# A change to a kernel

A Trainium2 kernel in raw Bass. Each change is traced through the code before it is run; then its result is given, and at the end why.

## The inputs

From the reference program:

~~~python
kernel_name = 'mk_vit_tower_d4_tok_img768_r4_b3973d'
~~~

The reference program's inputs, by name, type and shape:

~~~text
x: float32 [16, 3, 96, 96]
L0_tok_W: float32 [192, 768]
L0_tok_b: float32 [192]
L0_tok_pos: float32 [1, 36, 192]
L0_attn_W_attn: float32 [192, 576]
L0_attn_b_attn: float32 [576]
L0_attn_W_proj: float32 [192, 192]
L0_attn_b_proj: float32 [192]
L0_ffn_router_w: float32 [192, 8]
L0_ffn_router_b: float32 [8]
L0_ffn_w1: float32 [8, 192, 512]
L0_ffn_w2: float32 [8, 192, 512]
L0_ffn_w3: float32 [8, 512, 192]
L1_attn_qkv_w: float32 [576, 192]
L1_attn_proj_w: float32 [192, 192]
L1_attn_proj_b: float32 [192]
L1_ffn_qkv_w: float32 [192, 2304]
L1_ffn_qkv_b: float32 [2304]
L1_ffn_q_norm_w: float32 [64]
L1_ffn_q_norm_b: float32 [64]
L1_ffn_k_norm_w: float32 [64]
L1_ffn_k_norm_b: float32 [64]
L1_ffn_wg_w: float32 [192, 10]
L1_ffn_wg0_w: float32 [192, 2]
L1_ffn_wg1_w: float32 [192, 2]
L1_ffn_proj_w: float32 [768, 192]
L1_ffn_proj_b: float32 [192]
L2_attn_gamma: float32 [192]
L2_attn_beta: float32 [192]
L2_attn_w_qkv: float32 [192, 2304]
L2_attn_w_out: float32 [768, 192]
L2_attn_b_out: float32 [192]
L2_ffn_w_router: float32 [8, 192]
L2_ffn_expert_bias: float32 [8]
L2_ffn_Wg: float32 [8, 384, 192]
L2_ffn_Wu: float32 [8, 384, 192]
L2_ffn_Wd: float32 [8, 192, 384]
L2_ffn_sg: float32 [384, 192]
L2_ffn_su: float32 [384, 192]
L2_ffn_sd: float32 [192, 384]
L3_attn_Wq: float32 [192, 192]
L3_attn_bq: float32 [192]
L3_attn_Wk: float32 [192, 192]
L3_attn_bk: float32 [192]
L3_attn_Wv: float32 [192, 192]
L3_attn_bv: float32 [192]
L3_attn_Wo: float32 [192, 192]
L3_attn_bo: float32 [192]
L3_ffn_router_w: float32 [16, 192]
L3_ffn_w1: float32 [192, 3072]
L3_ffn_w2: float32 [3072, 192]
~~~

## The kernel

This version passes the check below. Parts that the changes do not touch are left out, as marked.

~~~python
from contextlib import ExitStack
import numpy as np
import concourse.bass as bass
from concourse import mybir
ALU = mybir.AluOpType
ACT = mybir.ActivationFunctionType
F32 = mybir.dt.float32
BF16 = mybir.dt.bfloat16
X = mybir.AxisListType.X
B, N, C = 16, 36, 192
NC_ = 2
CR = (128, C - 128)
CB = (CR[0], CR[1] + 1)
TP = 96
NG = B * N // TP
TAU = 3
HB = 8
HN = HB * N
NB = N // TAU
TOKF = 768 // 128
VW = 64
EPS = 1e-5
FEPS = float(np.finfo(np.float32).eps)
class Attn:
    def __init__(self, name, heads_of_group, dim, slot, stride, token_major, rope=False, qk_norm=False,
                 mask=None, gated=False, double_ln=False):
        self.name, self.hg, self.dim, self.slot, self.stride = name, heads_of_group, dim, slot, stride
        self.ng = 12 // heads_of_group
        self.fq = heads_of_group * dim
        self.fv = heads_of_group * slot
        self.rows = heads_of_group * stride
        self.tm, self.rope, self.qk_norm = token_major, rope, qk_norm
        self.mask, self.gated, self.double_ln = mask, gated, double_ln
        self.v0 = self.ng * 2 * self.fq
        self.width = self.v0 + self.ng * self.fv
# ... lines 36 to 42 stand in the diff
        return u % self.ng, u // self.ng
class Moe:
    def __init__(self, name, slots, chunks, up, act, experts, topk, owner, lag):
        self.name, self.slots, self.chunks, self.up, self.act = name, slots, chunks, up, act
        self.experts, self.topk, self.owner, self.lag = experts, topk, owner, lag
        self.gated = {"l0f": 7, "l2f": 11, "l3f": 17}[name]
        self.rings = 1 if name == "l0f" else 2
        self.bank = 0 if up else 2
        self.per = chunks * 2
        self.units = slots * self.per
# ... lines 53 to 73 left out
        u, before = self.at(i), self.at(i - 1) if i else 0
        return i == 0 or (self.expert(u), self.unit(u)[1]) != (self.expert(before), self.unit(before)[1])
A0 = Attn("l0a", 3, 16, 32, N, True, rope=True, mask="causal")
# ... lines 77 to 79 left out
ATTNS = [A0, A1, A2, A3]
# ... lines 81 to 84 left out
MOES = [M0, M2, M3]
A0.then, A1.then, A2.then, A3.then = M0, None, M2, M3
UNIT0 = {a.name: sum(x.units for x in ATTNS[:i]) for i, a in enumerate(ATTNS)}
TM0 = {A0.name: 0, A1.name: A0.units}
# ... lines 89 to 94 left out
RING = 2
PARTS = 9
# ... lines 97 to 100 left out
PADDED = [A0, A1, A3]
# ... lines 102 to 106 left out
CONSTS = ["ident", "posb", "bias0", "mh", "rope", "masks", "bias", "gb", "qn", "ebias", "wr0", "wr1", "wr2", "wr3", "sel"]
# ... lines 108 to 126 left out
def bass_vit_tower(nc, t, out):
    with ExitStack() as ctx:
# ... lines 129 to 132 left out
        PS = ctx.enter_context(nc.psum_tensor("PS", [128, 8, 512], F32))
        PSF = PS[:, :, :].rearrange("p b n -> p (b n)")
# ... lines 135 to 139 left out
        H = sb("H", [TP, NG, C])
        XN = sb("XN", [TP, NG, 256])
        XT = sb("XT", [128, NC_, B * N])
        ACC = sb("ACC", [128, NG, C])
# ... lines 144 to 152 left out
        cst = sb("cst", [128, 128])
        mh = sb("mh", [128, 6])
        nhalf = sb("nhalf", [128, 16])
        tri = sb("tri", [128, 16, 16])
        rope = sb("rope", [TP, 2, TAU, 96])
        masks = sb("masks", [108, 2, N])
# ... lines 159 to 161 left out
        qn = sb("qn", [128, 4])
        qs = sb("qs", [128, 4])
# ... lines 164 to 173 left out
        RD = [sb(f"RD{r}", [128, 4 * C]) for r in range(RING)]
        ACCB = MIX[0:TP, 4 * HN:4 * HN + NG * C // 2].bitcast(BF16).rearrange("p (g f) -> p g f", g=NG)
        SG = [MIX[:, r * HN:(r + 1) * HN] for r in range(2)]
        T2 = ACC[0:TP, 0:4, :].rearrange("p g f -> p (g f)")
        sm = sb("sm", [128, 4, HB])
        ssq = sb("ssq", [TP, 3, 12])
# ... lines 180 to 191 left out
        DW = [sb("DW0", [128, 4, 2 * C], F32R)]
# ... lines 193 to 195 left out
        with ExitStack() as place:
            def sb1(name, shape, dt=F32):
                return place.enter_context(nc.sbuf_tensor(name, shape, dt))
            QB = [sb1(f"QB{r}", [128, HB, 128]) for r in range(2)]
            KS = [sb1(f"KS{r}", [128, HN]) for r in range(2)]
            VS = sb1("VS", [128, HB, 768])
            ES = [sb1(f"ES{r}", [128, HN]) for r in range(2)]
            PN = [sb1(f"PN{r}", [128, HB, VW]) for r in range(2)]
            PT = [sb1(f"PT{r}", [128, 512]) for r in range(2)]
            TX = [sb1(f"TX{r}", [TP, TAU * 256]) for r in range(2)]
# ... lines 206 to 211 left out
        def weight(m, e, j):
            if m is M2:
                flat = wqkv["l1f"][:, :, :].rearrange("p c f -> p (c f)")
            elif e < 6:
# ... lines 216 to 219 left out
        def picks(m, e):
            c = e if m.experts == 8 else 8 + e
            return selr[:, c:c + 1].to_broadcast([128, 128])
# ... lines 223 to 227 left out
        DW.append(sb("DW1", [128, 4, 2 * C], F32R))
        AH = [sb(f"AH{r}", [128, HN], F32R) for r in range(PARTS)]
        AL = [sb(f"AL{r}", [128, HN], F32R) for r in range(PARTS)]
        S = {n: sem(n) for n in (
            "in_first", "in_const", "gu_in0", "gu_in1", "dn_in0", "dn_in1", "out_written", "h_out",
            "centred", "patch_summed", "pads",
            "ln_stats", "ln_rstd", "ln_normed", "ln_turned", "xt0_ready", "xt1_ready", "xv0_ready", "xv1_ready",
            "x_high", "x1_high", "x1_low", "x_split",
            "tm_ready", "tm_square", "tm_taken", "tm_sum", "tm_rstd", "tm_done", "qk_ready", "q_sb", "q1_sb", "k_sb", "v_ready", "v_sb",
            "s_ready", "s_taken", "e_ready", "p_sb", "pt_ready", "pt_sb", "o_ready", "o_sb", "y_ready",
            "bias_added", "y_taken", "qk_pads",
            "logits", "gates_made", "gates_in", "r_shift", "r_tanh", "r_half", "r_square", "r_exp",
            "g_ready", "sg_ready", "a_ready", "am_ready", "ah_hi", "ah_lo", "w3_done",
            "gu_hi", "gu_lo", "dn_hi", "dn_lo",
            "comb_made", "ct_ready", "ct_sb", "cb_ready", "cb_sb0", "cb_sb1", "f_sb", "ysum_ready",
            "grid_ready", "grid_sb", "grid_s", "grid_e", "grid_o", "grid_turned", "grid_osb",
            "dve_step", "pool_step",
# ... lines 245 to 252 left out
        FIRST = CONSTS.index("bias0") + 1
        consts = [(dst[tuple(slice(None) for _ in dst.shape)], t[n]) for dst, n in zip(
            [cst, posb, bias[:, 0, :], mh, rope, masks, bias[:, 1:, :], gb, qn, ebias, *wr, sel], CONSTS)]
        def xt_copy(copy, c, j, grid):
            k, cols = CR[c], slice(HN * j, HN * (j + 1))
            if grid:
                for tau in range(TAU):
                    o = XT[0:k, c, cols].rearrange("k (s b m t) -> k t b s m", s=3, b=HB, t=TAU)[:, tau]
                    i = PS[0:k, 4 + 2 * j + c, tau * TP:(tau + 1) * TP].rearrange("k (b s m) -> k b s m", b=HB, s=3)
# ... lines 262 to 268 left out
        def xv_half(c, j, rows):
            return XV[0:rows, c, :].rearrange("k (b n) -> k b n", b=B)[:, HB * j:HB * (j + 1), 0:N]
# ... lines 271 to 275 left out
        def q_views(a, u, h):
            q = QB[u % 2][0:a.fq, :, h * a.stride:h * a.stride + N]
            if a.tm:
                return (q.rearrange("f b (n t) -> f b n t", t=TAU),
                        PS[0:a.fq, 0, 0:HN].rearrange("f (t b n) -> f b n t", t=TAU, b=HB))
            return q, PS[0:a.fq, 0, 0:HN].rearrange("f (b n) -> f b n", b=HB)
        block = ctx.enter_context(nc.Block())
        def tile(ap2, j, tau, width=TP):
            return ap2[:, HN * j + tau:HN * (j + 1):TAU]
        @block.sync
        def _(sp):
# ... lines 287 to 289 left out
            def qkv(a):
                for c in range(NC_):
                    sp.dma_start(wqkv[a.name][0:CB[c], c, :], t[f"wqkv_{a.name}_{c}"]).then_inc(in_att[a.name], 16)
# ... lines 293 to 315 left out
            for c in range(NC_):
                sp.dma_start(wg[0:CB[c], c, :], t[f"wg_{c}"]).then_inc(in_att["grid"], 16)
# ... lines 318 to 327 left out
            for hh in range(2):
                for par in range(2):
                    sp.dma_start(GH[N * hh:N * (hh + 1), par], GP[VW * par:VW * par + N, hh]).then_inc(S["gates_in"], 16)
            sp.wait_ge(S["v_ready"], V0["l2a"])
            sp.wait_ge(S["tm_ready"], TM0["l1f"] + A1.units)
# ... lines 333 to 349 left out
        def _(pe):
            mm, tr = nc.tensor.matmul, nc.tensor.transpose
# ... lines 352 to 369 left out
            def router(i, e, stage, j):
                wait_xt(stage, j)
                if j == 0:
                    pe.wait_ge(S["x_split"], 2 * MOES.index(STAGES[stage][1]) + 1)
# ... lines 374 to 379 left out
            def moe(m, stage):
                u0, mi = MU0[m.name], MOES.index(m)
# ... lines 382 to 426 left out
                def down(i):
                    u = m.at(i)
                    s, j, ch = m.unit(u)
                    I = u0 + i
# ... lines 431 to 436 left out
                    W, hi, lo = DW[s % RING][:, ch], AH[I % PARTS][:, :], AL[I % PARTS][:, :]
# ... lines 438 to 443 left out
                    mm(FB(j, 1), both, lo, start=False, stop=final).then_inc(S["w3_done"], 1)
                def by_tokens(j):
                    f1, f2 = summed(m, j, 0), summed(m, j, 1)
# ... lines 447 to 475 left out
            def attention(a, stage):
                u0 = UNIT0[a.name]
                W, P2 = wqkv[a.name], wp[a.name]
                def gate_logits():
                    wait_xv(a, 1)
                    for i in range(HB):
                        for c in range(NC_):
                            last = mm(PS[:, 0, i * GRP:(i + 1) * GRP], XV[0:CB[c], c, 2 * i * VW:2 * (i + 1) * VW],
                                      wr[1][0:CB[c], c, :], start=(c == 0), stop=(c == NC_ - 1))
                    last.then_inc(S["logits"], 1)
                def token_major(u):
                    g, j = a.unit(u)
                    if u >= 1:
                        if a.qk_norm:
                            pe.wait_ge(S["tm_taken"], u)
                        else:
                            pe.wait_ge(S["tm_done"], TM0[a.name] + u)
                    if g == 0:
                        wait_xt(stage, j)
                    for tau in range(TAU):
                        for c in range(NC_):
                            last = mm(PSF[0:TP, 1024 + tau * 2 * a.fq:1024 + (tau + 1) * 2 * a.fq],
                                      tile(XT[0:CB[c], c, 0:B * N], j, tau),
                                      W[0:CB[c], c, g * 2 * a.fq:(g + 1) * 2 * a.fq],
                                      start=(c == 0), stop=(c == NC_ - 1))
                    last.then_inc(S["tm_ready"], 1)
                def qk(u):
                    g, j = a.unit(u)
                    U = u0 + u
                    if a.tm:
                        pe.wait_ge(S["tm_done"], TM0[a.name] + u + 1)
                    if a.gated and u == 0:
                        pe.wait_ge(S["r_shift"], 2)
# ... lines 509 to 523 stand in the diff
                                last = tr(PS[0:a.fq, k, tau * TP:(tau + 1) * TP],
                                          TX[u % 2][:, (2 * tau + k) * a.fq:(2 * tau + k + 1) * a.fq],
                                          cst[0:TP, 0:TP])
                        else:
                            for c in range(NC_):
                                off = (2 * g + k) * a.fq
                                last = mm(PS[0:a.fq, k, 0:HN].rearrange("f (b n) -> f b n", b=HB), W[0:CB[c], c, off:off + a.fq],
                                          xv_half(c, j, CB[c]), start=(c == 0), stop=(c == NC_ - 1))
                    last.then_inc(S["qk_ready"], 1)
                def values(j, p):
                    pair, part = 4 * j + p // a.vparts, p % a.vparts
                    wait_xv(a, j)
                    if p >= 2:
                        pe.wait_ge(S["v_sb"], V0[a.name] + j * a.vpieces + p - 1)
                    for c in range(NC_):
                        last = mm(PS[:, 4 + 2 * j + p % 2, 0:384], XV[0:CB[c], c, 2 * pair * VW:2 * (pair + 1) * VW],
                                  W[0:CB[c], c, a.v0 + 384 * part:a.v0 + 384 * (part + 1)],
                                  start=(c == 0), stop=(c == NC_ - 1))
                    last.then_inc(S["v_ready"], 1)
                def scores(u):
# ... lines 544 to 558 stand in the diff
                    last.then_inc(S["s_ready"], 1)
                def turn_probs(u):
                    U = u0 + u
                    pe.wait_ge(S["p_sb"], U + 1)
                    if u >= 1:
                        pe.wait_ge(S["pt_sb"], U)
                    for i in range(HB // 2):
                        last = tr(PS[:, 4, i * 128:i * 128 + a.rows], PN[u % 2][0:a.rows, 2 * i:2 * i + 2, :],
                                  cst[0:a.rows, 0:a.rows])
                    last.then_inc(S["pt_ready"], 1)
                def mix(u):
                    U = u0 + u
                    pe.wait_ge(S["pt_sb"], U + 1)
                    if u == 0:
                        pe.wait_ge(S["v_sb"], V0[a.name] + 2 * a.vpieces)
# ... lines 574 to 576 left out
                    for b in range(HB):
                        i, r = b // 2, VW * (b % 2)
                        for h in range(a.hg):
                            last = mm(OB[a.slot * h:a.slot * (h + 1), b % 2, i * N:(i + 1) * N],
# ... lines 581 to 584 left out
                def output(tiles, groups):
                    for t6 in tiles:
                        for g in groups:
                            last = mm(Y(t6), tile(OT[0:a.fv, g * B * N:(g + 1) * B * N], t6 // TAU, t6 % TAU), P2[:, g, :],
                                      start=(g == 0 and t6 % TAU != 1), stop=(g == a.ng - 1), skip_group_check=True)
# ... lines 590 to 592 left out
                pe.wait_ge(S["in_const"], 16 * (len(consts) - FIRST))
                if a.gated:
                    pe.wait_ge(S["centred"], 1)
                for i in range(a.units + lag + 4):
# ... lines 597 to 615 left out
                    if i == a.first_out:
                        pe.wait_ge(S["o_sb"], u0 + a.ng)
                        if a.qk_norm:
                            pe.wait_ge(S["tm_taken"], a.units)
                        elif a.tm:
                            pe.wait_ge(S["tm_done"], TM0[a.name] + a.units)
                        output(range(TAU), range(a.ng)).then_inc(S["y_ready"], 1)
                    late = i - lag - a.units
                    if late == 2:
                        pe.wait_ge(S["o_sb"], u0 + a.units - 2)
# ... lines 626 to 628 left out
                pe.wait_ge(S["s_taken"], u0 + a.units)
                turn(stage + 1, 0)
                pe.wait_ge(S["o_sb"], u0 + a.units)
# ... lines 632 to 675 left out
            pe.wait_ge(S["in_first"], 16 * FIRST)
# ... lines 677 to 685 left out
        def _(act):
            activation = nc.scalar.activation
            def evac_xt(k, kind, a, j):
# ... lines 689 to 695 left out
                if kind == "attn":
                    copy(xv_half(0, j, 128).rearrange("k b (m t) -> k t b m", t=TAU),
                         PS[:, 4 + 2 * j, 0:HN].rearrange("k (t b m) -> k t b m", t=TAU, b=HB)).then_inc(S["xv0_ready"], 1)
# ... lines 699 to 710 left out
            def up_high(m, s, part):
# ... lines 712 to 716 left out
                activation(WH[r][:, part, 0:m.width], RG[r][:, part, 0:m.width], ACT.Copy).then_inc(S["gu_hi"], 1)
            def down_high(m, s):
# ... lines 719 to 722 left out
                activation(DW[r][:, 0:m.chunks, 0:C], RD[r][:, 0:m.chunks * C].rearrange("p (k f) -> p k f", f=C),
                           ACT.Copy).then_inc(S["dn_hi"], 1)
            def moe(m, k):
                u0, mi = MU0[m.name], MOES.index(m)
                def gate(u):
# ... lines 728 to 733 left out
                    else:
                        if u >= 12 * m.rings:
                            act.wait_ge(S["ah_lo"], u0 + m.place(u - 12 * m.rings) + 1)
                        activation(af(m, u), PS[:, m.bank + u % 2, 0:HN], m.act).then_inc(S["a_ready"], 1)
                def high(i):
# ... lines 739 to 741 left out
                    else:
                        act.wait_ge(S["a_ready"], u0 + u + 1)
                    if I >= PARTS:
                        act.wait_ge(S["w3_done"], I - PARTS + 1)
                    activation(AH[I % PARTS][:, :], af(m, u), ACT.Copy).then_inc(S["ah_hi"], 1)
                def weights_turned():
                    act.wait_ge(S["ct_ready"], mi + 1)
                    e2 = 2 * m.experts
                    activation(CT[0:e2, :].rearrange("p (j n) -> p j n", j=2), PS[0:e2, 4:7:2, 0:HN],
                               ACT.Copy).then_inc(S["ct_sb"], 1)
                def spread(e):
                    act.wait_ge(S["cb_ready"], 16 * mi + 2 * e + 1)
                    activation(weight(m, e, 0), PS[:, 6, 0:HN], ACT.Copy).then_inc(cb_sb[0], 1)
# ... lines 755 to 778 left out
                for j in range(2):
                    act.wait_ge(S["w3_done"], u0 + m.half_end(j))
                    for part in range(2):
                        activation(summed(m, j, part), FB(j, part), ACT.Copy).then_inc(S["f_sb"], 1)
            def router_tanh(i, w):
                act.wait_ge(S["r_shift"], i + 1)
                activation(rl[0:TP, 1, 0:w], rl[0:TP, 0, 0:w], ACT.Tanh, scale=1.0 / 16).then_inc(S["r_tanh"], 1)
            def router_squares(i, w):
# ... lines 787 to 789 left out
                activation(x, x, ACT.Square, bias=nhalf[0:TP, 0:1]).then_inc(S["r_square"], 1)
                act.wait_ge(S["r_square"], n + 1)
                activation(x, x, ACT.Square, scale=4.0).then_inc(S["r_square"], 1)
# ... lines 793 to 797 left out
            def attention(a, stage):
                u0 = UNIT0[a.name]
                def keys(u):
                    U = u0 + u
                    act.wait_ge(S["qk_ready"], U + 1)
                    if U >= 2:
                        act.wait_ge(S["s_ready"], U - 1)
                    if a.tm:
                        o = KS[u % 2][0:a.fq, :].rearrange("f (p t) -> f t p", t=TAU)
                        i = PS[0:a.fq, 1, 0:HN].rearrange("f (t p) -> f t p", t=TAU)
                    else:
# ... lines 809 to 825 stand in the diff
                        activation(o, i, ACT.Copy).then_inc(S["k_sb"], 1)
                def queries(u):
                    U = u0 + u
                    if u == 0:
                        act.wait_ge(S["pads"], PADDED.index(a) + 1)
# ... lines 831 to 841 stand in the diff
                    o = 384 * (p % a.vparts)
                    activation(VS[:, 4 * j + p // a.vparts, o:o + 384], PS[:, 4 + 2 * j + p % 2, 0:384],
                               ACT.Copy).then_inc(S["v_sb"], 1)
                def exps(u):
                    U = u0 + u
# ... lines 847 to 849 left out
                def probs_turned(u):
                    U = u0 + u
# ... lines 852 to 855 left out
                    activation(view(PT[u % 2][:, :]), view(PS[:, 4, :]), ACT.Copy).then_inc(S["pt_sb"], 1)
                def outs(u):
                    U = u0 + u
# ... lines 859 to 861 left out
                    activation(OT[0:a.fv, o:o + HN].rearrange("f (i r n) -> f r i n", i=4, r=2),
                               OB[0:a.fv, :, :].rearrange("f r (i n) -> f r i n", i=4), ACT.Copy).then_inc(S["o_sb"], 1)
                def square(u):
                    n = u + 1
                    act.wait_ge(S["tm_ready"], TM0[a.name] + n)
                    if u >= 1:
                        act.wait_ge(S["tm_sum"], u)
                    activation(T2[:, :], PSF[0:TP, 1024:1024 + TAU * 256], ACT.Square).then_inc(S["tm_square"], 1)
                    act.wait_ge(S["qk_ready"], u0 + u - 1)
                    activation(TX[u % 2][:, :], PSF[0:TP, 1024:1024 + TAU * 256], ACT.Copy).then_inc(S["tm_taken"], 1)
                lag = 1 if a.tm else 0
                for i in range(a.units + lag + 4):
                    if a.qk_norm and i < a.units:
                        square(i)
                    if i == 0:
                        for p in range(a.vpieces):
# ... lines 878 to 880 left out
                            if a.gated and p == 7:
                                router_exp(1, HB * GRP, 128)
                    for p in pieces(a, i):
                        vals(1, p)
                    if 0 <= i - lag < a.units:
                        keys(i - lag)
                        if a.tm:
# ... lines 888 to 894 left out
                    if a.then and 4 <= i < 6:
                        up_high(a.then, 0, i - 4)
                    if a.then and i == 6:
                        down_high(a.then, 0)
# ... lines 899 to 908 stand in the diff
                e = sg1[:, 1, 0:108]
                activation(e, e, ACT.Exp, scale=0.25).then_inc(S["grid_e"], 1)
            def grid_attention(stage):
                for i in range(0, NG):
# ... lines 913 to 915 left out
                    activation(GQ[:, i * 576:(i + 1) * 576].rearrange("p (n w) -> p n w", n=2),
                               PS[0:TP, 2 * (i % 2):2 * (i % 2) + 2, 0:288], ACT.Copy).then_inc(S["grid_sb"], 1)
                    if i == NG - 2:
                        exponential(0)
                for j in range(2):
                    for g in range(TAU * j, TAU * (j + 1)):
                        act.wait_ge(S["grid_turned"], g + 1)
                        activation(GT[:, 3 * g * TP:3 * (g + 1) * TP], PS[0:64, 4 + g % 2, 0:3 * TP],
                                   ACT.Copy).then_inc(S["grid_osb"], 1)
                    if j == 0:
                        exponential(1)
            for n, (dst, src) in enumerate(consts):
                nc.scalar.dma_start(dst, src).then_inc(S["in_first" if n < FIRST else "in_const"], 16)
            y = 0
            for i, (kind, arg) in enumerate(STAGES):
                if kind == "moe":
                    moe(arg, i)
                    continue
                y += 1
                if arg is A3:
                    clear_pairs()
                evac_xt(i, kind, arg, 0)
                if kind == "attn":
                    act.wait_ge(S["in_const"], 16 * (len(consts) - FIRST))
# ... lines 940 to 943 left out
        def _(dve):
            V = nc.vector
            count = [0]
            def link(ins):
                count[0] += 1
                ins.then_inc(S["dve_step"], 1)
                dve.wait_ge(S["dve_step"], count[0])
            def statistics(n, src, j):
# ... lines 952 to 958 left out
                V.tensor_scalar(var[:, TAU * j:TAU * (j + 1)], mv[:, TAU * j:TAU * (j + 1), 1], EPS, None,
                                ALU.add).then_inc(S["ln_stats"], 1)
            def normalised(n, src, j):
                dve.wait_ge(S["ln_rstd"], n + 1)
                for g in range(TAU * j, TAU * (j + 1)):
                    last = V.tensor_scalar(XN[:, g, 0:C], src[:, g, 0:C], mv[:, g, 0:1], rstd[:, g:g + 1],
                                           ALU.subtract, ALU.mult)
                return last
            def evac_xt(k, kind, a, j):
                def copy(o, i):
                    if kind == "attn" and a.double_ln:
                        return V.tensor_scalar(o, i, gb[0:64, 1:2], gb[0:64, 3:4], ALU.mult, ALU.add)
# ... lines 971 to 973 left out
                if kind == "attn":
                    dve.wait_ge(S["xt1_ready"], 2 * k + j + 1)
                    V.tensor_copy(xv_half(1, j, CB[1]), XT[0:CB[1], 1, HN * j:HN * (j + 1)].rearrange("k (b n) -> k b n", b=HB)
                                  ).then_inc(S["xv1_ready"], 1)
            def layer_norm(k, j, parts=(0, 1, 2)):
# ... lines 979 to 987 left out
                if double and 1 in parts:
                    link(normalised(n, H, j))
                n, src = (n + 1, XN) if double else (n, H)
                if 1 in parts:
# ... lines 992 to 1002 stand in the diff
                r = s % RING
                dve.wait_ge(S["gu_hi"], 2 * slot_index(m, s) + part + 1)
                V.tensor_tensor(WL[r][:, part, 0:m.width], RG[r][:, part, 0:m.width],
                                WH[r][:, part, 0:m.width].bitcast(F32), ALU.subtract).then_inc(S["gu_lo"], 1)
            def down_low(m, s):
                r = s % RING
                dve.wait_ge(S["dn_hi"], slot_index(m, s) + 1)
                raw, W = RD[r][:, 0:m.chunks * C].rearrange("p (k f) -> p k f", f=C), DW[r][:, 0:m.chunks, :]
                V.tensor_tensor(W[:, :, 256:384], raw[:, :, 0:128], W[:, :, 0:128].bitcast(F32), ALU.subtract)
                V.tensor_tensor(W[:, :, C:256], raw[:, :, 128:C], W[:, :, 128:C].bitcast(F32),
                                ALU.subtract).then_inc(S["dn_lo"], 1)
            def split_x(m, j):
                mi, cols = MOES.index(m), slice(HN * j, HN * (j + 1))
# ... lines 1016 to 1021 left out
            def softmax(rows, w, parts, logits, add=None):
                G = w[0]
                view = lambda k, o, n: rl[0:rows, k, 0:G * w[1]].rearrange("p (g e) -> p g e", g=G)[:, :, o:o + n]
                for n_, (o, n) in enumerate(parts):
                    link(V.tensor_reduce(rs[0:rows, n_, 0:G], logits[:, :, o:o + n], X, ALU.max))
                    last = V.tensor_tensor(view(0, o, n), logits[:, :, o:o + n],
                                           rs[0:rows, n_, 0:G].unsqueeze(2).to_broadcast([rows, G, n]), ALU.subtract)
                return last, view
            def normalise(rows, w, parts, view, r):
                dve.wait_ge(S["r_exp"], r + 1)
                G = w[0]
# ... lines 1033 to 1084 left out
            def router_mask(m, view, chosen):
                mask = view(3, 0, m.experts)
# ... lines 1087 to 1089 left out
                if m is M0:
                    V.tensor_scalar(CB2[:, :, 0:m.experts], mask, -1.0e38, None, ALU.is_lt).then_inc(S["comb_made"], 1)
# ... lines 1092 to 1120 left out
            def moe(m, k):
                u0, mi = MU0[m.name], MOES.index(m)
                def product(u):
                    U = u0 + u
                    dve.wait_ge(S["sg_ready"], SG0[m.name] + u + 1)
                    if u >= 12 * m.rings:
                        dve.wait_ge(S["ah_lo"], u0 + m.place(u - 12 * m.rings) + 1)
                    V.tensor_tensor(af(m, u), SG[u % 2][:, :], PS[:, 2 + u % 2, 0:HN], ALU.mult).then_inc(S["a_ready"], 1)
                def weigh(i):
                    u = m.at(i)
                    dve.wait_ge(S["a_ready"], u0 + u + 1)
                    dve.wait_ge(S["cb_ready"], 16 * mi + m.run(i) + 1)
                    V.tensor_tensor(af(m, u), af(m, u), PS[:, m.run(i) % 2, 0:HN], ALU.mult).then_inc(S["am_ready"], 1)
# ... lines 1134 to 1180 left out
            def stream(k, j):
# ... lines 1182 to 1190 left out
                elif kind == "moe":
                    dve.wait_ge(S["ysum_ready"], 2 * MOES.index(a) + j + 1)
# ... lines 1193 to 1208 left out
                else:
# ... lines 1210 to 1213 left out
                    V.tensor_tensor(flat, PS[0:TP, 2 - 2 * j, 0:2 * C], flat, ALU.add)
                    last = V.tensor_tensor(H[:, g + 2, :], Y(g + 2), H[:, g + 2, :], ALU.add)
# ... lines 1216 to 1220 left out
            def gates(a):
                dve.wait_ge(S["logits"], 2)
                logits = PS[:, 0, 0:HB * GRP].rearrange("p (g e) -> p g e", g=HB)
                parts = [(0, 10), (10, 2), (12, 2)]
                last, view = softmax(128, (HB, GRP), parts, logits)
                last.then_inc(S["r_shift"], 1)
                normalise(128, (HB, GRP), parts, view, 1)
                p, m10 = view(2, 0, 10), view(3, 0, 10)
                top_mask(m10, p, 128, HB, 10, 2)
                link(V.tensor_tensor(m10, m10, p, ALU.mult))
                tot = rs[:, 0, 0:HB]
                link(V.tensor_reduce(tot, m10, X, ALU.add))
# ... lines 1233 to 1235 left out
                link(V.tensor_scalar(w0, w0, 4.0, None, ALU.mult))
                link(V.tensor_tensor(tot, tot, view(2, 10, 2)[:, :, 1], ALU.mult))
                link(V.tensor_tensor(m10, m10, tot.unsqueeze(2).to_broadcast([128, HB, 10]), ALU.mult))
                sh = view(2, 12, 2)
                link(V.tensor_tensor(sh, sh, w0[:, :, 0:1].to_broadcast([128, HB, 2]), ALU.mult))
                for hh in range(2):
                    V.tensor_copy(GP[:, hh, 0, :], sh[:, :, hh])
                    last = V.tensor_copy(GP[:, hh, 1:6, :].rearrange("p g b -> p b g"), m10[:, :, hh:10:2])
# ... lines 1244 to 1270 stand in the diff
                    V.tensor_scalar(ssq[:, 1, :], ssq[:, 0, :], 1.0 / 64, EPS, ALU.mult, ALU.add).then_inc(S["tm_sum"], 1)
# ... lines 1272 to 1285 stand in the diff
                    last.then_inc(S["q_sb"], 1)
                def shift(u):
                    U = u0 + u
                    dve.wait_ge(S["s_ready"], U + 1)
                    if U >= 2:
                        dve.wait_ge(S["p_sb"], U - 1)
# ... lines 1292 to 1298 stand in the diff
                    link(V.tensor_reduce(mx, s, X, ALU.max))
                    V.tensor_tensor(e, s, mx.unsqueeze(2).to_broadcast([a.rows, HB, N]),
                                    ALU.subtract).then_inc(S["s_taken"], 1)
                def norm(u):
                    U = u0 + u
                    dve.wait_ge(S["e_ready"], U + 1)
                    e = ES[u % 2][0:a.rows, :].rearrange("p (b k) -> p b k", b=HB)
                    tot, inv = sm[0:a.rows, 1, :], sm[0:a.rows, 2, :]
                    link(V.tensor_reduce(tot, e, X, ALU.add))
                    link(V.reciprocal(inv, tot))
                    if a.gated:
# ... lines 1310 to 1313 left out
                        link(V.tensor_tensor(pairs, pairs, GH[:, :, g, 4 * j:4 * (j + 1)], ALU.mult))
                    if u == 0 and a in PADDED:
                        dve.wait_ge(S["pads"], PADDED.index(a) + 1)
                    if U >= 2:
                        dve.wait_ge(S["pt_ready"], U - 1)
                    V.tensor_tensor(PN[u % 2][0:a.rows, :, 0:N], e, inv.unsqueeze(2).to_broadcast([a.rows, HB, N]),
                                    ALU.mult).then_inc(S["p_sb"], 1)
                lag = 1 if a.tm else 0
# ... lines 1322 to 1335 stand in the diff
                        norm(i - lag - 2)
                    if a.then and 5 <= i < 7:
                        up_low(a.then, 0, i - 5)
                    if a.then and i == 7:
                        down_low(a.then, 0)
                    if 0 <= i - a.first_out - 1 < 3:
                        layer_norm(stage + 1, 0, (i - a.first_out - 1,))
            def grid_attention():
                qkv = GQ.rearrange("p (j k f) -> p j k f", j=2, k=3)
                for j in range(2):
                    dve.wait_ge(S["grid_sb"], 3 * j + 3)
                    prod, q, k = grid_product(j)
                    link(V.tensor_tensor(prod.rearrange("p (q k f) -> p q k f", q=3, k=3), q, k, ALU.mult))
                    sc = sg1[:, 0, 0:108]
                    link(V.tensor_reduce(sc, prod.rearrange("p (s d) -> p s d", d=16), X, ALU.add))
# ... lines 1351 to 1354 left out
                    V.tensor_tensor(e3, s3, mx.unsqueeze(3).to_broadcast([TP, 3, 12, 3]),
                                    ALU.subtract).then_inc(S["grid_s"], 1)
                    dve.wait_ge(S["grid_e"], j + 1)
                    link(V.tensor_reduce(mx, e3, X, ALU.add))
                    link(V.reciprocal(mx, mx))
                    link(V.tensor_tensor(e3, e3, mx.unsqueeze(3).to_broadcast([TP, 3, 12, 3]), ALU.mult))
# ... lines 1361 to 1363 left out
                    for ki in range(3):
                        v = qkv[:, j, ki, 2 * C:3 * C].rearrange("p (n d) -> p n d", n=12)
                        w = p4[:, :, ki, :].unsqueeze(3).to_broadcast([TP, 3, 12, 16])
                        vv = v.unsqueeze(1).to_broadcast([TP, 3, 12, 16])
                        link(V.tensor_tensor(o if ki == 0 else tmp, w, vv, ALU.mult))
                        if ki:
                            last = V.tensor_tensor(o, o, tmp, ALU.add)
# ... lines 1371 to 1378 left out
            dve.wait_ge(S["in_first"], 16 * FIRST)
            for i, (kind, arg) in enumerate(STAGES):
                if i == 0 or STAGES[i - 1][0] != "attn":
                    layer_norm(i, 0)
                second_half_in(i)
# ... lines 1384 to 1395 stand in the diff
            for j in range(2):
                stream(len(STAGES), j)
        @block.gpsimd
        def _(pool):
            G = nc.gpsimd
            count = [0]
            def link(ins):
                count[0] += 1
                ins.then_inc(S["pool_step"], 1)
                pool.wait_ge(S["pool_step"], count[0])
            G.memset(nhalf[:, :], -0.5)
            link(G.memset(tri[:, :, :], 1.0))
            link(G.affine_select(out=tri[:, :, :], in_=tri[:, :, :], compare_op=ALU.is_gt, fill=0.0, base=0,
                                 pattern=[[1, 16], [-1, 16]], channel_multiplier=0))
            def pads(a):
# ... lines 1411 to 1416 stand in the diff
                if arg is A0 or arg is A1:
                    pads(arg)
                for j in range(2):
                    for second in range(2 if double else 1):
                        pool.wait_ge(S["ln_stats"], n + 1)
                        r = rstd[:, TAU * j:TAU * (j + 1)]
                        G.tensor_tensor(r, var[:, TAU * j:TAU * (j + 1)], nhalf[0:TP, 0:TAU], ALU.pow).then_inc(S["ln_rstd"], 1)
                        n += 1
                if arg is A3:
                    pads(arg)
                if arg is A0:
                    pool.wait_ge(S["in_const"], 16 * (len(consts) - FIRST))
                if kind != "moe":
                    pool.wait_ge(S["ln_normed"], 2 * i + 2)
                    G.tensor_tensor(H[:, :, :], H[:, :, :], bias[:, 1 + y, :].unsqueeze(1).to_broadcast([TP, NG, C]),
                                    ALU.add).then_inc(S["bias_added"], 1)
                    y += 1
                elif arg.up:
                    mi, u0 = MOES.index(arg), MU0[arg.name]
                    for n_ in range(arg.units):
                        u = arg.at(n_)
                        if not arg.weighted(u):
                            continue
                        j, e = arg.unit(u)[1], arg.expert(u)
                        pool.wait_ge(S["a_ready"], u0 + u + 1)
                        pool.wait_ge(cb_sb[j], 8 * mi + e + 1)
                        G.tensor_tensor(af(arg, u), af(arg, u), weight(arg, e, j), ALU.mult).then_inc(S["am_ready"], 1)
                if kind == "attn" and arg.qk_norm:
                    for u in range(arg.units):
                        pool.wait_ge(S["tm_sum"], u + 1)
                        G.tensor_tensor(ssq[:, 2, :], ssq[:, 1, :], nhalf[0:TP, 0:12], ALU.pow).then_inc(S["tm_rstd"], 1)
def layouts(a):
# ... lines 1449 to 1518 left out
    mh = z(128, 6)
# ... lines 1520 to 1530 left out
    t["rope"] = np.stack([np.tile(w[tok], (1, 1, 6)) for w in (cos, sin)], axis=1)
# ... lines 1532 to 1534 left out
    t["masks"] = np.stack([np.tile(w, (3, 1)) for w in (causal, band)], axis=1)
# ... lines 1536 to 1548 left out
~~~

## The check

Each version is built for the chip and then run in the instruction-level simulator with its race detector on. The run must end, and the outputs must be finite and agree with the reference within bounds. A version can fail by a data race, a semaphore race, a deadlock, NaN or inf, wrong values, a read of memory that it has not written, or a refusal by the build. The simulator fills memory that was never written with NaN and refuses most reads of bytes that still belong to an earlier tile. The race detector takes semaphore waits and drains, with what follows from them, as order. Queue order serves between TensorE's matmuls and transposes, except in the row-tile case below; on another engine it does not order a compute instruction's write after an earlier compute instruction's read, whatever the distance. It also counts as data races, when nothing orders them, two engines on one PSUM bank and 32-partition quadrant, reads included; two matmuls from different row tiles of one tiling mode into one bank and quadrant; and two Pool instructions in which different Q7 cores both read or both write the same 16 partitions, the cores being counted from each operand's start partition. A wait on an engine's compute instruction covers its earlier compute instructions. Most reads of SBUF or PSUM bytes last written under another tensor's name are refused, padding included.

## Change 1, to the kernel above

~~~diff
--- before.py
+++ after.py
@@ -36,7 +36,7 @@
         self.vparts = self.ng * self.fv // 384
         self.vpieces = 4 * self.vparts
         self.units = 2 * self.ng
-        self.paired = dim == 16 and not token_major
+        self.paired = dim == 16
         self.lag = 1 if token_major else 0
         self.first_out = max(self.ng + self.lag + 4, self.units + 1 if token_major else 0)
     def unit(self, u):
@@ -509,15 +509,24 @@
                     if u >= 1:
                         pe.wait_ge(S["q_sb"], U)
                         pe.wait_ge(S["k_sb"], U)
-                        if a.paired:
+                        if a.paired and not a.tm:
                             pe.wait_ge(S["q1_sb"], u)
                     for k in range(2):
-                        if a.paired:
+                        if a.paired and a.tm:
+                            for tau in range(TAU):
+                                for r in range(2):
+                                    o = (2 * tau + k) * VW
+                                    last = mm(PS[VW * r:VW * (r + 1), k, tau * TP // 2:(tau + 1) * TP // 2].rearrange("f (i m) -> f i m", m=NB),
+                                              TX[u % 2][:, o:o + VW],
+                                              cst[0:TP, 0:TP].rearrange("p (i r m) -> p r i m", r=2, m=NB)[:, r],
+                                              start=True, stop=True)
+                        elif a.paired:
+                            wide = VW if k == 0 else a.fq
                             for r in range(2):
                                 for c in range(NC_):
                                     off = (2 * g + k) * a.fq
-                                    last = mm(PS[VW * r:VW * r + a.fq, k, 0:HN // 2].rearrange("f (b n) -> f b n", n=N),
-                                              W[0:CB[c], c, off:off + a.fq], xv_half(c, j, CB[c])[:, r:HB:2, :],
+                                    last = mm(PS[VW * r:VW * r + wide, k, 0:HN // 2].rearrange("f (b n) -> f b n", n=N),
+                                              W[0:CB[c], c, off:off + wide], xv_half(c, j, CB[c])[:, r:HB:2, :],
                                               start=(c == 0), stop=(c == NC_ - 1))
                         elif a.tm:
                             for tau in range(TAU):
@@ -544,15 +553,19 @@
                     U = u0 + u
                     pe.wait_ge(S["q_sb"], U + 1)
                     pe.wait_ge(S["k_sb"], U + 1)
-                    if a.paired:
+                    if a.paired and not a.tm:
                         pe.wait_ge(S["q1_sb"], u + 1)
                     if u == 0:
                         pe.wait_ge(S["v_sb"], V0[a.name] + a.vpieces)
                     if u >= 1:
                         pe.wait_ge(S["s_taken"], U)
+                    masked = a is A0
+                    if masked:
+                        mm(PS[0:a.rows, 5, 0:HN], cst[0:a.rows, 0:a.rows],
+                           masks[:, 0, :].unsqueeze(1).to_broadcast([a.rows, HB, N]), start=True, stop=False, skip_group_check=True)
                     for i in range(HB // 2 if a.paired else 0):
                         last = mm(PS[0:a.rows, 5, 2 * i * N:2 * (i + 1) * N], QB[u % 2][0:VW + a.fq, i, 0:a.rows],
-                                  KS[u % 2][0:VW + a.fq, 2 * i * N:2 * (i + 1) * N], start=True, stop=True)
+                                  KS[u % 2][0:VW + a.fq, 2 * i * N:2 * (i + 1) * N], start=not masked, stop=True, skip_group_check=masked)
                     for b in range(0 if a.paired else HB):
                         last = mm(PS[0:a.rows, 5, b * N:(b + 1) * N], QB[u % 2][0:a.fq, b, 0:a.rows],
                                   KS[u % 2][0:a.fq, b * N:(b + 1) * N], start=True, stop=True)
@@ -809,17 +822,21 @@
                         o, i = KS[u % 2][0:a.fq, :], PS[0:a.fq, 1, 0:HN]
                     if a.paired:
                         if u == 0:
-                            act.wait_ge(S["qk_pads"], 1)
+                            act.wait_ge(S["qk_pads"], PADDED.index(a) // 2 + 1)
                         for r in range(2):
                             rows = slice(VW * r, VW * r + a.fq)
+                            if a.tm:
+                                o = KS[u % 2][rows, :].rearrange("f (i r m t) -> f r t i m", r=2, m=NB, t=TAU)[:, r]
+                                last = activation(o, PS[rows, 1, 0:HN // 2].rearrange("f (t i m) -> f t i m", t=TAU, m=NB), ACT.Copy)
+                                continue
                             last = activation(KS[u % 2][rows, :].rearrange("f (i r n) -> f i r n", r=2, n=N)[:, :, r],
                                               PS[rows, 1, 0:HN // 2].rearrange("f (i n) -> f i n", n=N), ACT.Copy)
                         last.then_inc(S["k_sb"], 1)
-                        for h in range(a.hg):
-                            last = activation(QB[u % 2][rows, 0:HB // 2, h * N:(h + 1) * N],
-                                              PS[rows, 0, 0:HN // 2].rearrange("f (i n) -> f i n", n=N), ACT.Copy,
-                                              scale=mh[rows, h:h + 1])
-                        last.then_inc(S["q1_sb"], 1)
+                        if not a.tm:
+                            rows, h = VW + a.fq, a.hg - 1
+                            activation(QB[u % 2][0:rows, 0:HB // 2, h * N:(h + 1) * N],
+                                       PS[0:rows, 0, 0:HN // 2].rearrange("f (i n) -> f i n", n=N), ACT.Copy,
+                                       scale=mh[0:rows, h:h + 1]).then_inc(S["q1_sb"], 1)
                     elif a.qk_norm:
                         activation(o, i, ACT.Identity, bias=qn[:, 3:4], scale=qn[:, 2:3]).then_inc(S["k_sb"], 1)
                     else:
@@ -831,11 +848,14 @@
                     if U >= 2:
                         act.wait_ge(S["s_ready"], U - 1)
                     for h in range(a.hg):
-                        o, i = q_views(a, u, h)
                         if a.qk_norm:
+                            o, i = q_views(a, u, h)
                             last = activation(o, i, ACT.Identity, bias=qs[:, 2 * h + 1:2 * h + 2], scale=qs[:, 2 * h:2 * h + 1])
                         else:
-                            last = activation(o, i, ACT.Copy, scale=mh[0:a.fq, h:h + 1])
+                            rows = VW + a.fq
+                            o = QB[u % 2][0:rows, 0:HB // 2, h * N:(h + 1) * N].rearrange("f i (m t) -> f t i m", t=TAU)
+                            last = activation(o, PS[0:rows, 0, 0:HN // 2].rearrange("f (t i m) -> f t i m", t=TAU, m=NB), ACT.Copy,
+                                              scale=mh[0:rows, h:h + 1])
                     last.then_inc(S["q_sb"], 1)
                 def vals(j, p):
                     act.wait_ge(S["v_ready"], V0[a.name] + j * a.vpieces + p + 1)
@@ -899,10 +919,9 @@
                     if a is A0 and i == 7:
                         activation(selr[:, :], sel[:, 0:24], ACT.Copy)
             def clear_pairs():
-                zero = nhalf[:, 0:1].to_broadcast([128, 4 * 128])
+                zero = nhalf[:, 0:1].to_broadcast([128, HN])
                 for r in range(2):
-                    activation(QB[r][:, 0:HB // 2, :].rearrange("p i n -> p (i n)"), zero, ACT.Copy, scale=0.0)
-                    last = activation(KS[r][:, :], zero[:, 0:HN], ACT.Copy, scale=0.0)
+                    last = activation(KS[r][:, :], zero, ACT.Copy, scale=0.0)
                 last.then_inc(S["qk_pads"], 1)
             def exponential(j):
                 act.wait_ge(S["grid_s"], j + 1)
@@ -992,11 +1011,36 @@
                     statistics(n, src, j)
                 if 2 in parts:
                     normalised(n, src, j).then_inc(S["ln_normed"], 1)
+            def rotate(a, u):
+                u0, f2 = UNIT0[a.name], TAU * 2 * a.fq
+                src, t2 = PSF[0:TP, 1024:1024 + f2], T2[:, 0:f2]
+                if u == 0:
+                    dve.wait_ge(S["qk_pads"], 1)
+                if u >= 2:
+                    dve.wait_ge(S["qk_ready"], u0 + u - 1)
+                dve.wait_ge(S["tm_ready"], TM0[a.name] + u + 1)
+                co = rope[:, 0, :, :].rearrange("p t f -> p (t f)")
+                si = rope[:, 1, :, :].rearrange("p t f -> p (t f)")
+                V.tensor_tensor(T2[:, f2:2 * f2], src, co, ALU.mult)
+                V.tensor_tensor(t2[:, 0:f2:2], src[:, 1:f2:2], si[:, 0:f2:2], ALU.mult)
+                link(V.tensor_tensor(t2[:, 1:f2:2], src[:, 0:f2:2], si[:, 1:f2:2], ALU.mult))
+                V.tensor_tensor(TX[u % 2][:, 0:2 * TAU * VW].rearrange("p (n x) -> p n x", x=VW)[:, :, 0:a.fq],
+                                T2[:, f2:2 * f2].rearrange("p (n x) -> p n x", x=a.fq),
+                                t2.rearrange("p (n x) -> p n x", x=a.fq), ALU.add).then_inc(S["tm_done"], 1)
+            def first_rotation(a):
+                dve.wait_ge(S["in_const"], 16 * (len(consts) - FIRST))
+                for h in range(2):
+                    V.tensor_scalar(qs[:, 2 * h:2 * h + 1], qn[:, 0:1], mh[:, 3 + h:4 + h], None, ALU.mult)
+                    last = V.tensor_scalar(qs[:, 2 * h + 1:2 * h + 2], qn[:, 1:2], mh[:, 3 + h:4 + h], None, ALU.mult)
+                link(last)
+                rotate(a, 0)
             def second_half_in(k):
                 kind, a = STAGES[k]
                 if kind != "moe":
                     evac_xt(k, kind, a, 0)
                 layer_norm(k, 1)
+                if a is A0:
+                    first_rotation(a)
                 if kind != "moe":
                     evac_xt(k, kind, a, 1)
             def up_low(m, s, part):
@@ -1244,27 +1288,12 @@
                 last.then_inc(S["gates_made"], 1)
             def attention(a, stage):
                 u0 = UNIT0[a.name]
-                def token_major(u):
-                    n = TM0[a.name] + u
-                    f2 = TAU * 2 * a.fq
-                    src = PSF[0:TP, 1024:1024 + f2]
-                    tx, t2 = TX[u % 2][:, 0:f2], T2[:, 0:f2]
-                    if a.rope:
-                        if u >= 2:
-                            dve.wait_ge(S["qk_ready"], u0 + u - 1)
-                        dve.wait_ge(S["tm_ready"], n + 1)
-                        co = rope[:, 0, :, :].rearrange("p t f -> p (t f)")
-                        si = rope[:, 1, :, :].rearrange("p t f -> p (t f)")
-                        V.tensor_tensor(tx, src, co, ALU.mult)
-                        V.tensor_tensor(t2[:, 0:f2:2], src[:, 1:f2:2], si[:, 0:f2:2], ALU.mult)
-                        link(V.tensor_tensor(t2[:, 1:f2:2], src[:, 0:f2:2], si[:, 1:f2:2], ALU.mult))
-                        V.tensor_tensor(tx, tx, t2, ALU.add).then_inc(S["tm_done"], 1)
-                    else:
-                        dve.wait_ge(S["tm_rstd"], u + 1)
-                        dve.wait_ge(S["tm_taken"], u + 1)
-                        V.tensor_tensor(tx.rearrange("p (h d) -> p h d", d=64), tx.rearrange("p (h d) -> p h d", d=64),
-                                        ssq[:, 2, :].unsqueeze(2).to_broadcast([TP, 12, 64]),
-                                        ALU.mult).then_inc(S["tm_done"], 1)
+                def normalised_heads(u):
+                    dve.wait_ge(S["tm_rstd"], u + 1)
+                    dve.wait_ge(S["tm_taken"], u + 1)
+                    tx = TX[u % 2][:, 0:TAU * 2 * a.fq].rearrange("p (h d) -> p h d", d=64)
+                    V.tensor_tensor(tx, tx, ssq[:, 2, :].unsqueeze(2).to_broadcast([TP, 12, 64]),
+                                    ALU.mult).then_inc(S["tm_done"], 1)
                 def mean_square(u):
                     dve.wait_ge(S["tm_square"], u + 1)
                     link(V.tensor_reduce(ssq[:, 0, :], T2[:, :].rearrange("p (h d) -> p h d", d=64), X, ALU.add))
@@ -1272,14 +1301,13 @@
                 def queries(u):
                     U = u0 + u
                     dve.wait_ge(S["qk_ready"], U + 1)
-                    if u == 0 and a.paired:
-                        dve.wait_ge(S["qk_pads"], 1)
                     if U >= 2:
                         dve.wait_ge(S["s_ready"], U - 1)
-                    for h in range(a.hg if a.paired else 0):
-                        last = V.tensor_scalar(QB[u % 2][0:a.fq, 0:HB // 2, h * N:(h + 1) * N],
-                                               PS[0:a.fq, 0, 0:HN // 2].rearrange("f (i n) -> f i n", n=N),
-                                               mh[0:a.fq, h:h + 1], None, ALU.mult)
+                    rows = VW + a.fq
+                    for h in range(a.hg - 1 if a.paired else 0):
+                        last = V.tensor_scalar(QB[u % 2][0:rows, 0:HB // 2, h * N:(h + 1) * N],
+                                               PS[0:rows, 0, 0:HN // 2].rearrange("f (i n) -> f i n", n=N),
+                                               mh[0:rows, h:h + 1], None, ALU.mult)
                     for h in range(0 if a.paired else a.hg):
                         o, i = q_views(a, u, h)
                         last = V.tensor_scalar(o, i, mh[0:a.fq, 3 + h:4 + h], None, ALU.mult)
@@ -1292,7 +1320,7 @@
                     s = PS[0:a.rows, 5, 0:HN].rearrange("p (b k) -> p b k", b=HB)
                     e = ES[u % 2][0:a.rows, :].rearrange("p (b k) -> p b k", b=HB)
                     mx = sm[0:a.rows, 0, :]
-                    if a.mask:
+                    if a.mask and a is not A0:
                         mk = masks[:, 0 if a.mask == "causal" else 1, :]
                         link(V.tensor_tensor(e, s, mk.unsqueeze(1).to_broadcast([a.rows, HB, N]), ALU.add))
                         s = e
@@ -1322,14 +1350,14 @@
                 for i in range(a.units + lag + 4):
                     if a.qk_norm and i < a.units:
                         mean_square(i)
-                    if a.rope and i < a.units:
-                        token_major(i)
+                    if a.rope and 1 <= i < a.units:
+                        rotate(a, i)
                     if not a.tm and 0 <= i - lag < a.units:
                         queries(i - lag)
                     if 0 <= i - lag - 1 < a.units:
                         shift(i - lag - 1)
                     if a.qk_norm and i < a.units:
-                        token_major(i)
+                        normalised_heads(i)
                     if a.gated and i == 0:
                         gates(a)
                     if 0 <= i - lag - 2 < a.units:
@@ -1384,12 +1412,6 @@
                 if kind == "moe":
                     moe(arg, i)
                 elif kind == "attn":
-                    if arg is A0:
-                        dve.wait_ge(S["in_const"], 16 * (len(consts) - FIRST))
-                        for h in range(2):
-                            V.tensor_scalar(qs[:, 2 * h:2 * h + 1], qn[:, 0:1], mh[:, 3 + h:4 + h], None, ALU.mult)
-                            last = V.tensor_scalar(qs[:, 2 * h + 1:2 * h + 2], qn[:, 1:2], mh[:, 3 + h:4 + h], None, ALU.mult)
-                        link(last)
                     attention(arg, i)
                 else:
                     grid_attention()
@@ -1411,6 +1433,11 @@
                 for r in range(2):
                     last = G.memset(PN[r][:, :, N:], 0.0)
                 last.then_inc(S["pads"], 1)
+                if a is A0:
+                    for r in range(2):
+                        G.memset(TX[r][:, 0:2 * TAU * VW], 0.0)
+                        last = G.memset(KS[r][:, :], 0.0)
+                    last.then_inc(S["qk_pads"], 1)
             y = n = 0
             for i, (kind, arg) in enumerate(STAGES):
                 double, moe = kind == "attn" and arg.double_ln, kind == "moe"
~~~

### Trace

1. The hunks, in order.
- `paired = dim == 16`: A0 (dim 16, token-major) becomes paired; fq = 48, rows = 108, ng = 4, units = 8.
- PE `qk`: A0 turns TX by matmul into PS banks 0 and 1, column tiles 0 and 64; A3's q matmul widens to VW = 64 columns; `q1_sb` wait only when not tm.
- PE `scores`: a mask matmul opens bank 5 for A0; score matmuls use `start=False`.
- ACT `keys`: `qk_pads` threshold changes; tm copy into KS; A3's `q1_sb` copy covers one head, rows 0:112.
- ACT `queries`: A0 writes QB rows 0:112 from bank 0.
- ACT `clear_pairs`: QB clear removed, KS clear kept.
- DVE: `rotate`, `first_rotation` added and called in `second_half_in`; T2 holds both products; TX gets stride 64.
- DVE `normalised_heads` split out; `queries` loses the `qk_pads` wait, does two heads over rows 0:112; `shift` skips A0's mask; qs block moved.
- Pool `pads(A0)`: memsets TX and KS, increments `qk_pads`.

2. `qk_pads` counts. Pool adds 1 in `pads(A0)`, ACT adds 1 in `clear_pairs` for A3. `PADDED.index(a) // 2 + 1` gives 1 for A0 and 2 for A3. ACT's increment follows its own `wait_ge(qk_pads, 1)` in A0's `keys(0)`, so value 1 can only come from Pool and value 2 only from ACT. DVE's wait for 1 in `rotate(a, 0)` precedes `tm_done`, which PE and then ACT depend on long before A3, so no other increment can meet it.

3. Order of `first_rotation`: can it deadlock? DVE waits `in_const` (ACT issues those DMAs at its start), `qk_pads` (Pool runs `pads` before its `ln_stats` waits, with no wait on another engine printed before it), and `tm_ready >= 1`. PE's `token_major(0)` has g = 0, j = 0 and needs `wait_xt(stage, 0)`: DVE's `evac_xt(k, kind, a, 0)` comes earlier in `second_half_in`. PE turns half 1 near the start of attention, presumably; that needs `ln_normed` from `layer_norm(k, 1)`, which DVE issues before `first_rotation`. The turn code (lines 352 to 369, 677 to 685) is left out. A turn of half 1 into banks 6 and 7 would be read by DVE's `evac_xt(…, 1)`, now after `rotate(a, 0)`. In trip i = 0 PE issues `token_major(0)` and the `values` pieces; their order in lines 597 to 615 is not printed. `values(0, p)` needs only half 0 (`wait_xv(a, 0)`) and ACT's `v_sb`. ACT's `evac_xt` of half 1 depends on PE. The printed lines show no cycle.

4. `rotate` buffers. f2 = 3·2·48 = 288; T2 has 4·192 = 768 columns, so 288:576 is inside. The three products end in `link`, which covers the earlier two. Write after read across trips: `rotate(u)` writes T2 that `rotate(u-1)`'s add read. It waits `tm_ready >= u+1`; PE's `token_major(u)` waited `tm_done >= u`, the increment on that add. Closed by that chain. TX[u % 2] is reused after `qk_ready >= u-1`, which is `qk(u-2)`. TX view: 384 columns as 6 slots of 64, 48 written in each; columns 48:64 stay zero from the memset, ordered by `qk_pads` before `rotate(0)` and hence before `rotate(1)` and PE. Slot n = 2·tau + k matches `token_major`'s layout tau·96 + k·48 and `o = (2*tau+k)*VW`. One PSUM input per instruction.

5. lhsT is TX[96, 64], rhs is identity columns picked from `(i r m)`: NB = 12, i = 4, so 48 columns for each r. A tile's row p is token tau + 3p = b·36 + 3m + tau, so p = 12b + m and b = 2i + r. The output is [64, 4, 12] at columns tau·48 to tau·48+48, partitions 0:64 or 64:128. All operands are fp32, the contraction starts at partition 0, and the column tiles are 0 and 64. Each matmul is a complete group; `start=True` clears bits, not data, per the Trainium skill, PSUM. All 128 partitions of columns 0:144 are written; rows 48:64 are zero.

6. ACT `keys` and `queries` for A0. KS view `(i r m t)` = 4·2·12·3 = 288; column i·72 + r·36 + 3m + t is token n = 3m + t of batch 2i + r. The other r block stays zero from the memset, and the same positions are rewritten on each trip. QB[0:112, i, h·36 + 3m + t] covers columns 0:108, all that `scores` reads. Only ACT reads the `qk` outputs in banks 0 and 1 for A0; PE's next `qk` waits `q_sb` and `k_sb`. `scale=mh[0:112, h]`: the old `q1_sb` copy used `mh[64:112, h]`, so those rows hold the head mask already; rows 48:64 come from `z(128, 6)` with fills left out. They multiply zeros, and KS rows 48:64 are zero, so the product is zero for any finite value.

7. `scores` for A0. The mask matmul: lhsT `cst[0:108, 0:108]`, rhs `masks[:, 0, :]` (108 partitions) broadcast with step 0 over HB, output 288 columns of bank 5 with `start=True`. It sets the bits on quadrants 0 to 3, columns 0:288; the four score matmuls with `start=False` add. K = 108 and K = 112 both use the full row tile. It is issued after `s_taken >= U`, which frees bank 5, and PE waited `in_const` at the start of attention. The identity times the mask gives 0·mask terms: an infinite mask would give NaN. The values of `causal` are left out. The broadcast moving operand has a 2-D output against a 3-D rhs; `picks` uses a broadcast as a PE operand, but whether the builder accepts this shape is not shown.

8. A3's `qk`. For k = 0, `wide = 64`: W columns off:off+64 with off at most 6·48 = 288, inside the width; rows 48:64 hold finite k features, and KS rows 48:64 are zero from `clear_pairs`. The QB clear is no longer needed because rows 0:112, i 0:4, columns 0:108 are all written.

9. A3's readers of bank 0. Before: DVE read `PS[0:48, 0]` (quadrants 0, 1), ACT read `PS[64:112, 0]` (quadrants 2, 3), disjoint. Now DVE `queries` reads `PS[0:rows, 0, 0:HN // 2]` with rows = 112, and ACT `keys` reads `PS[0:rows, 0, 0:HN // 2]` for h = 2, also rows 0:112. Is either ordered after the other? DVE waits `qk_ready >= U+1` and `s_ready >= U-1`. ACT waits `qk_ready >= U+1`, `s_ready >= U-1`, and `qk_pads` at u = 0. The loop calls `keys(i - lag)` with no wait on `q_sb`; DVE has no wait on `q1_sb` or `k_sb`. At i = 0 DVE runs `queries(0)` first, ACT runs its `vals(0, p)` then `keys(0)`; `vals` waits `v_ready`, from PE. A chain through PE would need PE to wait `q_sb >= U+1` before a signal ACT sees earlier than `keys(u)`; that wait is in `scores(u)`, which also needs `k_sb >= U+1` from `keys(u)` itself, and in `qk(u+1)`. Neither precedes `keys(u)`. Two engines read bank 0, quadrants 0 to 3, unordered; the Trainium skill, PSUM, states that read against read on one bank and quadrant collides, and the check counts it as a race. This assumes A3 is the paired non-tm block, as `clear_pairs` under `arg is A3` shows.

10. Remaining places. `normalised_heads` keeps its waits. `shift` for A0 now reads bank 5 directly after the same waits on `s_ready` and `p_sb`. qs is written earlier, after `in_const`, and linked. No new buffer is allocated.

11. Weighing. The build risk in step 7 and an infinite mask would come earlier but rest on unseen lines. The bank 0 conflict of step 9 follows from printed lines and holds on every schedule from A3's first unit. The forecast is a data race on PSUM bank 0 between DVE `queries` and ACT's `q1_sb` copy.

Verdict before the run: it fails with a data race (chance of passing: 7 in 100).

### Result

The version failed with a data race.

~~~text
PsumBankConflict: PSUM bank conflict (core 0): Activation READ(PS) and the earlier DVE READ(PS) both use PSUM bank 0, partitions 0-31, and nothing orders them: the earlier instruction is DVE instruction #964 and engine Activation is only synchronized with DVE instructions through #960.
Prior Instruction I-9700 : DVE TensorScalarPtr out=[dt.float32@QB0_set+36:[[1024, 112], [128, 4], [1, 36]]] in=[dt.float32@PS_set:[[4096, 112], [1, 144]], dt.float32@mh_set+1:[[6, 112], [1, 1]]] op0=AluOpType.mult reverse0=False op1=AluOpType.bypass reverse1=False apply_transpose=False is_tensor_scalar_addr=False is_scalar_tensor_tensor=False is_tensor_tensor_scan=False negate_second_output=False  update:S[q_sb]++1
Current Instruction I-7358 : ACT Activation out=[dt.float32@QB0_set+72:[[1024, 112], [128, 4], [1, 36]]] in=[dt.float32@PS_set:[[4096, 112], [1, 144]], 0, dt.float32@mh_set+2:[[6, 112], [1, 1]], 0] func=ActivationFunctionType.Copy  update:S[q1_sb]++1
~~~

## Trying a fix

Step 9 found this: DVE #964 is the `mh_set+1` head that raises `q_sb`, and ACT I-7358, raising `q1_sb`, is ordered only through #960. ACT needs `q_sb >= U + 1` before that copy; waiting after `k_sb` leaves the key copies overlapped.

~~~diff
--- before.py
+++ after.py
@@ -834,4 +834,5 @@
                         last.then_inc(S["k_sb"], 1)
                         if not a.tm:
+                            act.wait_ge(S["q_sb"], U + 1)
                             rows, h = VW + a.fq, a.hg - 1
                             activation(QB[u % 2][0:rows, 0:HB // 2, h * N:(h + 1) * N],
~~~

The wait covers both DVE head copies of the unit. In the other direction, DVE's next read follows `qk_ready`, whose matmuls waited for `q1_sb`. DVE `queries(u)` needs nothing from ACT's `keys(u)`, so no cycle shows in printed lines, and the next `q_sb` increment follows the wait through `q1_sb`. The left-out loop calls could still bring a deadlock, and wrong values from A0's mask or new layouts may have been hidden; both seem unlikely. Chance of passing: 88 in 100.

The patched version passed the check.

The patched version passed, so the run bears out the added order and meets no deadlock in the loop calls that the try left as unseen; it was not run on a chip. The patch cures the fault: ACT's third-head copy now follows DVE's two. It gives up the overlap of those copies but keeps the head split and the one 112-row copy per head. Giving DVE all three heads would be another place to mend.

## Why change 1 failed

The deciding rule comes from the Trainium skill, PSUM: two engines on one bank and one 32-partition quadrant collide, read against read included. Before the change the split went by partition: DVE read `PS[0:a.fq, 0, ...]`, partitions 0 to 47, and ACT read partitions 64 to 111, so disjoint quadrants protected the pair. A chip would be harmed when the reads overlap in time: the same page reports status 1004 and mostly wrong data.

The trace in hindsight. Step 9 decided it, with the right pair, bank and missing wait; its figures recount (rows 0:112, quadrants 0 to 3).

Step 3 guessed PE's order ("presumably") from left-out turn code. Steps 6 and 7 rested on the unprinted fills of `mh` and values of `causal`. Step 8's bound 6·48 = 288 and step 9's choice of A3 took that block's unprinted shape; the message confirms 112 rows and 144 columns without naming the block.

The patched version keeps `first_rotation`, the mask matmul with its broadcast operand and the widened q matmul as change 1 wrote them, so its pass settles the deadlock, build and NaN doubts for the simulator. The trace named no second fault, and none showed.

To carry over. When a PSUM copy shared by ScalarE and VectorE is re-split by head or column instead of by partition, recount the bank and 32-partition quadrants each engine reads, and look for a wait, direct or through a chain of waits, between them wherever those overlap, reads included.
